# A change to a kernel

A Trainium2 kernel in raw Bass. Each change is traced through the code before it is run; then its result is given, and at the end why.

## The inputs

The reference program's inputs, by name, type and shape:

~~~text
x: float32 [16, 256, 128]
ctx_768: float32 [16, 64, 96]
mask_1x1xSxS2_bk0: bool [1, 1, 256, 64]
g_xattn: float32 [4]
g_ffn: float32 [4]
L0_xattn_Wq: float32 [128, 512]
L0_xattn_Wk: float32 [96, 512]
L0_xattn_Wv: float32 [96, 512]
L0_xattn_Wo: float32 [512, 128]
L0_xattn_bo: float32 [128]
L0_ffn_gate_w: float32 [8, 128]
L0_ffn_down_w: float32 [8, 64, 128]
L0_ffn_down_b: float32 [8, 64]
L0_ffn_up_w: float32 [8, 128, 64]
L0_ffn_up_b: float32 [8, 128]
L1_xattn_wq: float32 [128, 128]
L1_xattn_bq: float32 [128]
L1_xattn_wk: float32 [96, 128]
L1_xattn_bk: float32 [128]
L1_xattn_wv: float32 [96, 128]
L1_xattn_bv: float32 [128]
L1_xattn_wo: float32 [128, 128]
L1_xattn_bo: float32 [128]
L1_ffn_router_w: float32 [128, 8]
L1_ffn_router_b: float32 [8]
L1_ffn_we_gate: float32 [8, 128, 128]
L1_ffn_we_up: float32 [8, 128, 128]
L1_ffn_we_down: float32 [8, 128, 128]
L2_xattn_Wq: float32 [128, 1024]
L2_xattn_Wk: float32 [96, 1024]
L2_xattn_Wv: float32 [96, 1024]
L2_xattn_Wo: float32 [1024, 128]
L2_xattn_bo: float32 [128]
L2_ffn_gate_w: float32 [8, 128]
L2_ffn_gate_bias: float32 [8]
L2_ffn_w1: float32 [8, 128, 128]
L2_ffn_w3: float32 [8, 128, 128]
L2_ffn_w2: float32 [8, 128, 128]
L2_ffn_sw1: float32 [256, 128]
L2_ffn_sw3: float32 [256, 128]
L2_ffn_sw2: float32 [128, 256]
L3_xattn_ln_gamma: float32 [128]
L3_xattn_ln_beta: float32 [128]
L3_xattn_Wq: float32 [128, 1024]
L3_xattn_Wkv: float32 [96, 2048]
L3_xattn_Wo: float32 [1024, 128]
L3_xattn_bo: float32 [128]
L3_ffn_clip_x: float32 [1]
L3_ffn_clip_down: float32 [1]
L3_ffn_w_gate: float32 [352, 128]
L3_ffn_w_up: float32 [352, 128]
L3_ffn_w_down: float32 [128, 352]
~~~

## The kernel

This version passes the check below. Parts that the changes do not touch are left out, as marked.

~~~python
from contextlib import ExitStack
import concourse.bass as bass
from concourse import mybir
F32 = mybir.dt.float32
BF16 = mybir.dt.bfloat16
F32R = mybir.dt.float32r
U8 = mybir.dt.uint8
ALU = mybir.AluOpType
ACT = mybir.ActivationFunctionType
AX = mybir.AxisListType
ds = bass.ds
P = 128
BATCHES = 16
SEQ = 256
D = 128
KEYS = 64
DC = 96
TILES = BATCHES * SEQ // P
BANK = 512
GROUPS = TILES // 4
EPS = 1e-5
EXPERTS = 8
UP0 = 2 * EXPERTS * P
MAGIC = 12582912.0
QMAX = 127.0
NEG = -1e30
BIG = 3e38
# ... lines 28 to 41 left out
ATTN = []
for _l, (_heads, _dh, _rows) in enumerate([(8, 64, DC), (16, 8, DC + 1), (16, 64, DC), (16, 64, DC)]):
    ATTN.append(Layer(_l, _heads, _dh, _rows, ATTN[:]))
FIRST, LAST = -5, 36
OPENING = (-5, -4, -3)
OPENING_EXPERT = {0: -5, 2: -4, 4: -3}
class Signals:
    def __init__(self, sem):
# ... lines 50 to 59 left out
        self.f3_loaded = sem("f3_loaded")
        self.consts_made = sem("consts_made")
        self.consts2 = sem("consts2")
        self.tg_made = sem("tg_made")
# ... lines 64 to 71 left out
        self.n_evac = sem("n_evac")
# ... lines 73 to 171 left out
def opening(step):
    for t in OPENING:
        step(t, t % 4, t // 4)
def beside(step, t, between):
    step(t, t % 4, t // 4, between)
def steps(eng, step):
    for t in range(OPENING[-1] + 1, 4):
        step(t, t % 4, t // 4)
    with eng.Fori(1, 6) as i:
        for r in range(4):
            step(4 * i + r, r, i)
    for t in range(24, LAST):
        step(t, t % 4, t // 4)
def is_tile(n):
    return not isinstance(n, int) or 0 <= n < TILES
def is_pair(n):
    return not isinstance(n, int) or 0 <= n < BATCHES // 2
def is_batch(b):
    return not isinstance(b, int) or 0 <= b < BATCHES
def done(eng, sem, n):
    if not isinstance(n, int) or n >= 0:
        eng.wait_ge(sem, n + 1)
def link(eng, sm, count):
    def step_done(ins):
        count[0] += 1
        ins.then_inc(sm, 1)
        eng.wait_ge(sm, count[0])
    return step_done
def flamingo_program(nc, io):
    with ExitStack() as ctx:
        def sb(name, shape, dt=F32):
            return ctx.enter_context(nc.sbuf_tensor(name, shape, dt))
        def ps(name, shape, dt=F32):
            return ctx.enter_context(nc.psum_tensor(name, shape, dt))
        def sem(name):
            return ctx.enter_context(nc.semaphore(name))
        S = [ps("S0", [P, 1024]), ps("S1", [P, 1024])]
        PT = ps("PT", [P, 1024])
        GV = ps("GV", [P, BANK])
        OX = ps("OX", [P, BANK])
        halves = lambda t: (t[:, 0:BANK], t[:, BANK:2 * BANK])
        m_banks = [halves(PT), halves(S[0])]
        n_banks = [(GV[:, :], OX[:, :]), halves(S[1])]
        def wT_bank(c):
            return halves(S[1 - c // 2 % 2])[c % 2]
# ... lines 217 to 221 left out
        G = arena[:, 4096:8192].rearrange("p (n c) -> p n c", n=4)
        V = arena[:, 8192:10240].rearrange("p (n c) -> p n c", n=2)
# ... lines 224 to 230 left out
        M = sb("M", [P, 16, D])
        N = sb("N", [P, 16, D])
        ctx_b = sb("ctx_b", [P, 2, KEYS])
        ident = sb("ident", [P, P])
        ident_bf = sb("ident_bf", [P, P], BF16)
        ones = sb("ones", [P, P])
        neg_half = sb("neg_half", [P, 1])
        eps = sb("eps", [P, 1])
# ... lines 239 to 339 left out
            def load(dst, src, sm):
                sp.dma_start(dst, src).then_inc(sm, 16)
# ... lines 342 to 404 left out
        W_LOADS = [64, 160, 224, 288]
        @block.gpsimd
        def _(pool):
            pool.memset(ident[:, :], 0.0).then_inc(s.consts_made, 1)
            pool.memset(ones[:, :], 1.0).then_inc(s.consts_made, 1)
            pool.memset(neg_half[:, :], -0.5).then_inc(s.consts_made, 1)
            pool.memset(eps[:, :], EPS).then_inc(s.consts_made, 1)
            pool.memset(magic[:, :], MAGIC).then_inc(s.consts_made, 1)
            pool.memset(neg_magic[:, :], -MAGIC).then_inc(s.consts_made, 1)
            pool.memset(hmask[:, :], 1.0).then_inc(s.consts_made, 1)
            pool.memset(q_in[:, :, :, :], 0.0).then_inc(s.consts_made, 1)
            pool.iota(rev[:, :], pattern=[[-1, 8]], base=8, channel_multiplier=0,
                      allow_small_or_imprecise_dtypes=True).then_inc(s.consts_made, 1)
            pool.wait_ge(s.consts_made, 9)
            pool.affine_select(out=ident[:, :], in_=ident[:, :], compare_op=ALU.not_equal, fill=1.0, base=0,
                               pattern=[[-1, P]], channel_multiplier=1).then_inc(s.consts2, 1)
# ... lines 421 to 426 left out
            def attention(a):
                steps_of_layer = sum(TILES * (1 if b.l != 3 else 6) for b in ATTN[:a.l])
                per = 6 if a.l == 3 else 1
                def step(t, r, i, between=None):
                    T = a.tile0 + t
                    b = 2 * i + (r + 3) // 2
                    if r % 2 == 1 and is_batch(b):
                        par = ((r + 3) // 2) % 2
                        done(pool, s.v_done, a.fill0 + a.halves * (b - 2) + a.halves - 1)
                        pool.tensor_copy(ctx_b[0:DC + 1, par, :], ctxT[0:DC + 1, ds(b * KEYS, KEYS)]).then_inc(s.ctx_b_done, 1)
                    n = t + 4
                    if is_tile(n):
                        j = r
                        done(pool, s.mv_done, a.tile0 + n)
                        pool.tensor_tensor(rstd[:, j, 0:1], mv[:, j, 1:2], eps[:, :], ALU.add).then_inc(s.rstd_step, 1)
                        pool.wait_ge(s.rstd_step, steps_of_layer + per * n + 1)
                        if a.l != 3:
                            pool.tensor_tensor(rstd[:, j, 1:2], rstd[:, j, 0:1], neg_half[:, :], ALU.pow).then_inc(s.rstd_done, 1)
                        else:
                            pool.tensor_tensor(rstd[:, j, 2:3], rstd[:, j, 0:1], neg_half[:, :], ALU.pow).then_inc(s.rstd_step, 1)
                            pool.wait_ge(s.rstd_step, steps_of_layer + per * n + 2)
                            pool.tensor_tensor(rstd[:, j, 3:4], mv[:, j, 1:2], rstd[:, j, 2:3], ALU.mult).then_inc(s.rstd_step, 1)
                            pool.wait_ge(s.rstd_step, steps_of_layer + per * n + 3)
                            pool.tensor_tensor(rstd[:, j, 3:4], rstd[:, j, 3:4], rstd[:, j, 2:3], ALU.mult).then_inc(s.rstd_step, 1)
                            pool.wait_ge(s.rstd_step, steps_of_layer + per * n + 4)
                            pool.tensor_tensor(rstd[:, j, 3:4], rstd[:, j, 3:4], eps[:, :], ALU.add).then_inc(s.rstd_step, 1)
                            pool.wait_ge(s.rstd_step, steps_of_layer + per * n + 5)
                            pool.tensor_tensor(rstd[:, j, 3:4], rstd[:, j, 3:4], neg_half[:, :], ALU.pow).then_inc(s.rstd_step, 1)
                            pool.wait_ge(s.rstd_step, steps_of_layer + per * n + 6)
                            pool.tensor_tensor(rstd[:, j, 1:2], rstd[:, j, 2:3], rstd[:, j, 3:4], ALU.mult).then_inc(s.rstd_done, 1)
                    n, q = t - 1, (r + 3) % 4
                    if is_tile(n):
                        done(pool, s.mv2_done, a.tile0 + n)
                        pool.tensor_tensor(rstd2[:, q, 0:1], mv2[:, q, 1:2], eps[:, :], ALU.add).then_inc(s.rstd2_step, 1)
                        pool.wait_ge(s.rstd2_step, a.tile0 + n + 1)
                        pool.tensor_tensor(rstd2[:, q, 1:2], rstd2[:, q, 0:1], neg_half[:, :], ALU.pow).then_inc(s.rstd2_done, 1)
                    n = t + 1
                    if is_tile(n):
                        done(pool, s.zinv_done, a.tile0 + n)
                        pr = probs[:, (r + 1) % 4, 0:a.H * KEYS].rearrange("p (h k) -> p h k", h=a.H)
                        z = zinv[:, (r + 1) % 2, 0:a.H].unsqueeze(2).to_broadcast([P, a.H, KEYS])
                        pool.tensor_tensor(pr, pr, z, ALU.mult).then_inc(s.probs_done, 1)
                    b = 2 * i + (r + 4) // 2
                    if a.l == 1 and r % 2 == 0 and is_batch(b):
                        par = ((r + 4) // 2) % 2
                        done(pool, s.scores_done, a.tile0 + 2 * b - 3)
                        src = kT[:, ds(b * KEYS, KEYS)].unsqueeze(1).to_broadcast([P, 16, KEYS])
                        msk = hmask[:, :].unsqueeze(2).to_broadcast([P, 16, KEYS])
                        pool.tensor_tensor(G[:, par, :].rearrange("p (h k) -> p h k", h=16), src, msk,
                                           ALU.mult).then_inc(s.kbd_made, 1)
                return step
            def split(high, low, src, sm, n):
                pool.tensor_copy(high, src).then_inc(sm, 1)
                pool.wait_ge(sm, n + 1)
                pool.tensor_tensor(low, src, high.bitcast(F32), ALU.subtract).then_inc(sm, 1)
            def split_tokens(l, g, par):
                split(xh[:, par, :].rearrange("p a t -> p (a t)"), xl[:, par, :].rearrange("p a t -> p (a t)"),
                      xnT[:, ds(g * BANK, BANK)], s.x_split, 2 * (GROUPS * l + g))
            def moe_splits(l):
                E, K0 = ffn_tiles[l], k0[l]
                pool.wait_ge(s.xnT_copied, TILES * l)
                for g in range(2):
                    split_tokens(l, g, slice(g, g + 1))
                with pool.Fori(2, GROUPS) as g:
                    pool.wait_ge(s.gu_done, E * g + (K0 - E))
                    split_tokens(l, g, ds(g % 2, 1))
# ... lines 493 to 538 left out
            def over_partitions(n):
                pool.wait_ge(s.amax_done, n + 1)
                pool.partition_all_reduce(gmax[:, n:n + 1], amax1[:, n:n + 1], P, bass.bass_isa.ReduceOp.max).then_inc(s.gmax_done, 1)
# ... lines 542 to 547 left out
            def add_y(g, r):
                done(pool, s.y_mul, g)
                pool.tensor_tensor(x[:, ds(4 * g, 4), :], y[:, r, :, :], x[:, ds(4 * g, 4), :], ALU.add).then_inc(s.y_done, 1)
# ... lines 551 to 556 left out
        def _(act):
# ... lines 558 to 560 left out
            def gates():
                act.wait_ge(s.gates_loaded, GATES)
                act.activation(tg[:, :], gates_in[:, :], ACT.Tanh).then_inc(s.tg_made, 1)
                act.activation(sig[:, :], clip_in[:, :], ACT.Exp, scale=-1.0).then_inc(s.sig_exp, 1)
                act.wait_ge(s.tg_made, 1)
            def prep(a, between=None):
                K = a.K
                for c in range(a.wchunks):
                    n = a.prep0 + c
                    act.wait_ge(s.wt_done, n + 1)
                    act.activation(wT[:, c, 0:P + 2 * K], wT_bank(c)[:, 0:P + 2 * K], ACT.Copy).then_inc(s.wt_evac, 1)
                if between:
                    between()
                if a.small:
                    for q in range(2):
                        act.wait_ge(s.kT_done, q + 1)
                        act.activation(kT[:, BANK * q:BANK * q + BANK], S[0][:, BANK * q:BANK * q + BANK], ACT.Copy).then_inc(s.m_evac, 1)
                for q in range(a.H // 8):
                    for out, banks, sm, func, scale in ((M, m_banks[q], s.m_evac, ACT.Copy, a.scale),
                                                        (N, n_banks[q], s.n_evac, ACT.Identity, tg[0:K, a.l:a.l + 1])):
                        if out is M and a.small:
                            continue
                        act.wait_ge(s.m_done if out is M else s.mn_done, (a.md0 if out is M else a.mn0) + q + 1)
                        by_parity = out[0:K, 8 * q:8 * q + 8, :].rearrange("p (c e) d -> p e c d", e=2)
                        for e in range(2):
                            ins = act.activation(by_parity[:, e, :, :], banks[e][0:K, :].rearrange("p (c d) -> p c d", d=D), func, scale=scale)
                        ins.then_inc(sm, 1)
            def attention(a):
                routed, rt0 = a.l in (1, 2), TILES * (a.l - 1)
                def step(t, r, i, between=None):
# ... lines 591 to 596 left out
                    if is_tile(n):
# ... lines 598 to 602 left out
                        if a.l == 3:
                            act.activation(dst, OX[:, 0:P], ACT.Identity, scale=ln_g[:, :], bias=ln_b[:, :]).then_inc(s.xT_evac, 1)
                        else:
                            act.activation(dst, OX[:, 0:P], ACT.Copy).then_inc(s.xT_evac, 1)
                    n = t - 3
                    if is_tile(n):
                        done(act, s.xT2_done, a.tile0 + n)
                        dst = xn2T[:, (r + 1) % 2, :] if routed else xnT[:, ds(n * P, P)]
                        act.activation(dst, OX[:, P:2 * P], ACT.Copy, accum_out=token_sum[:, ds(n, 1)] if a.l == 0 else None).then_inc(s.xT2_evac, 1)
                    if routed and is_tile(t - 4):
                        done(act, s.router_done, rt0 + t - 4)
                        act.activation(lg[:, ds(t - 4, 1), :].rearrange("p a e -> p (a e)"), OX[:, 3 * P:3 * P + 8],
                                       ACT.Copy).then_inc(s.router_evac, 1)
                    def filled(k):
# ... lines 617 to 663 left out
            act.wait_ge(s.f0_logits, 1)
            act.activation(lg[0:16, 0, :], OX[0:16, 0:8], ACT.Copy, scale=1.0 / SEQ).then_inc(s.f0_lg, 1)
            act.wait_ge(s.route_step, ROUTE["exp0_ready"])
            act.activation(ra[0:16, 0, :], lg[0:16, 1, :], ACT.Exp).then_inc(s.f0_exp, 1)
            prep(ATTN[1])
            act.wait_ge(s.f0_router_T, 1)
            act.activation(w0T[:, :], OX[0:8, 0:BATCHES], ACT.Copy).then_inc(s.f0_T_evac, 1)
            act.wait_ge(s.f0_cols, 1)
            act.activation(w0col[:, :, :].rearrange("p j b -> p (j b)"), GV[:, 0:64], ACT.Copy).then_inc(s.f0_T_evac, 1)
            act.wait_ge(s.f0_loaded, 64)
            def gelu(g, r):
                for j in range(4):
                    done(act, s.up0_done, 4 * g + j)
                    if j == 0:
                        done(act, s.down0_done, g - 2)
                    act.activation(h0[:, r, j, :], S[j // 2][:, BANK * (j % 2):BANK * (j % 2) + BANK], ACT.Gelu,
                                   bias=db_col[:, j:j + 1]).then_inc(s.act0_done, 1)
# ... lines 681 to 687 left out
                def one(k, e):
                    done(act, s.gu_done, k)
                    done(act, s.hid_done, k - 2)
                    act.activation(silu[:, e % 2, :], S[0][:, BANK * (e % 2):BANK * (e % 2) + BANK], ACT.Silu).then_inc(s.silu_done, 1)
# ... lines 692 to 707 left out
            def second_exp():
                act.wait_ge(s.route_step, ROUTE["exp1_ready"])
                act.activation(r2[:, :], r1[:, :], ACT.Exp).then_inc(s.route_exp, 1)
# ... lines 711 to 731 left out
            def gate3(g):
                act.activation(xnT[:, ds(g * BANK, BANK)], xnT[:, ds(g * BANK, BANK)], ACT.Identity,
                               scale=sx[:, 1:2], bias=magic[:, :]).then_inc(s.x_scaled, 1)
            def integers_x(g):
                if isinstance(g, int) and g < 2:
                    act.wait_ge(s.x01_clamped, g + 1)
                else:
                    done(act, s.xq_clamped, g - 2)
                act.activation(xq[:, ds(g, 1), :].rearrange("p a t -> p (a t)"), xnT[:, ds(g * BANK, BANK)], ACT.Identity,
                               bias=neg_magic[:, :]).then_inc(s.xq_made, 1)
            def silu_of(g, c):
                done(act, s.gu3_done, 3 * g + c)
                done(act, s.h3_done, 3 * (g - 1) + c)
                src = S[0][:, BANK * c:BANK * c + BANK] if c < 2 else PT[:, 0:BANK]
                act.activation(silu3[:, c, :], src, ACT.Silu, scale=gscale[:, c:c + 1]).then_inc(s.silu3_done, 1)
            def group3(g):
                for c in range(3):
                    silu_of(g, c)
                if not isinstance(g, int) or g + 3 < GROUPS:
                    gate3(g + 3)
                if not isinstance(g, int) or g + 2 < GROUPS:
                    integers_x(g + 2)
# ... lines 754 to 763 left out
            def scale_h2(g):
                hv = hid3[:, 2, g * BANK:(g + 1) * BANK]
                act.activation(hv, hv, ACT.Identity, scale=sx[:, 3:4], bias=magic[:, :]).then_inc(s.h2_scaled, 1)
            def integers_h(g):
                done(act, s.h_scaled, g)
                done(act, s.h2_scaled, g)
                done(act, s.down3_done, g - 2)
                act.activation(hq[:, g % 2, :, :], hid3[:, :, g * BANK:(g + 1) * BANK], ACT.Identity, bias=neg_magic[:, :]).then_inc(s.hq_made, 1)
# ... lines 772 to 778 left out
        def _(dve):
            dve.memset(ctxT[DC:P, :], 1.0).then_inc(s.ctx_ones, 1)
            def prep(a):
                if a.l:
                    dve.wait_ge(s.add_row_made, 2 * a.l)
                dve.tensor_scalar(add_row[:, :], bo_in[:, a.l, :], tg[:, a.l:a.l + 1], 1.0 / a.H, ALU.mult, ALU.mult).then_inc(s.add_row_made, 1)
                dve.wait_ge(s.add_row_made, 2 * a.l + 1)
                row = N[DC:DC + 1, 0:a.H, :]
                bias = add_row[DC:DC + 1, :].unsqueeze(1).to_broadcast([1, a.H, D])
                if a.small:
                    dve.wait_ge(s.n_evac, a.mn0 + a.H // 8)
                    dve.tensor_tensor(row, row, bias, ALU.add).then_inc(s.add_row_made, 1)
                else:
                    dve.tensor_copy(row, bias).then_inc(s.add_row_made, 1)
            def attention(a):
                H = a.H
                W = H * KEYS
                def tokens(n):
                    return x[:, ds(n, 1), :].rearrange("p a d -> p (a d)")
                def step(t, r, i, between=None):
                    if is_tile(t - 1):
                        T, xt = a.tile0 + t - 1, tokens(t - 1)
                        dve.wait_ge(s.out_done, T + 1)
                        if a.l == 3:
                            dve.scalar_tensor_tensor(out=xt, in0=OX[:, 2 * P:3 * P], scalar=mask_row[:, (r + 1) % 2:(r + 1) % 2 + 1], in1=xt,
                                                     op0=ALU.add, op1=ALU.add).then_inc(s.x_done, 1)
                        else:
                            dve.tensor_tensor(xt, OX[:, 2 * P:3 * P], xt, ALU.add).then_inc(s.x_done, 1)
                    if is_tile(t + 4):
                        dve.bn_stats(stats[:, r, :], tokens(t + 4)).then_inc(s.stats_done, 1)
# ... lines 809 to 853 left out
                    if is_tile(n):
                        T = a.tile0 + n
# ... lines 856 to 876 left out
            def at(name):
                assert ROUTE[name] == route_count[0], (name, route_count[0])
# ... lines 879 to 928 left out
            def scale0(g, r):
                for j in range(4):
                    done(dve, s.act0_done, 4 * g + j)
                    for q in range(2):
                        hv = h0[:, r, j, 256 * q:256 * q + 256]
                        ins = dve.tensor_scalar(hv, hv, w0col[:, j, ds(2 * g + q, 1)], None, ALU.mult)
                    ins.then_inc(s.gated0_done, 1)
            def add0(g, r):
                done(dve, s.down0_done, g)
                xg = x[:, ds(4 * g, 4), :].rearrange("p t d -> p (t d)")
                dve.tensor_tensor(xg, PT[:, BANK * r:BANK * r + BANK], xg, ALU.add).then_inc(s.x0_done, 1)
            scale0(0, 0)
            scale0(1, 1)
            add0(0, 0)
            prep(ATTN[1])
            dve.wait_ge(s.f3_loaded, 80)
            dve.wait_ge(s.sig_exp, 1)
            q = link(dve, s.q_step, [0])
            q(dve.tensor_reduce(q_max[:, 0:6], q_in[:, 0:2, :, :].rearrange("p a c d -> p (a c) d"), AX.X, ALU.max, apply_absolute_value=True))
            q(dve.tensor_reduce(q_max[:, 6:7], q_in[:, 2, :, :].rearrange("p c d -> p (c d)"), AX.X, ALU.max, apply_absolute_value=True))
            for n in (2, 5):
                q(dve.memset(q_max[96:P, n:n + 1], 1.0))
            q(dve.tensor_scalar(q_max[:, 0:7], q_max[:, 0:7], 1.0 / QMAX, None, ALU.mult))
            q(dve.reciprocal(q_inv[:, 0:7], q_max[:, 0:7]))
            q(dve.tensor_scalar(row_d[:, :], ident[:, :], q_max[:, 6:7], tg[:, 7:8], ALU.mult, ALU.mult))
            q(dve.tensor_scalar(sig[:, :], sig[:, :], 1.0, None, ALU.add))
            q(dve.reciprocal(sig[:, :], sig[:, :]))
            q(dve.tensor_scalar(sig[:, :], sig[:, :], 1.0 / QMAX, None, ALU.mult))
            with dve.Fori(1, 4) as i:
                scale0(2 * i, 0)
                add0(2 * i - 1, 1)
                scale0(2 * i + 1, 1)
                add0(2 * i, 0)
            step1 = attention(ATTN[1])
            opening(step1)
            add0(GROUPS - 1, 1)
            dve.wait_ge(s.x0_done, GROUPS)
            steps(dve, step1)
            def bct(v):
                return v.unsqueeze(2).to_broadcast([P, TILES, 8])
            def moe(l, step):
                E, K0 = ffn_tiles[l], k0[l]
                def product(k, e):
                    done(dve, s.silu_done, k)
                    done(dve, s.down_done, k - 2)
                    dve.tensor_tensor(hid[:, e % 2, :], S[1][:, BANK * (e % 2):BANK * (e % 2) + BANK], silu[:, e % 2, :],
                                      ALU.mult).then_inc(s.hid_done, 1)
                def gather(k, g, e):
                    done(dve, s.down_done, k)
                    done(dve, s.acc_done, k - 1)
                    for q in range(4):
                        xt = x[:, ds(4 * g + q, 1), :].rearrange("p a d -> p (a d)")
                        ins = dve.scalar_tensor_tensor(
                            out=xt, in0=PT[:, BANK * (e % 2) + P * q:BANK * (e % 2) + P * q + P],
                            scalar=gate[:, ds(4 * g + q, 1), e:e + 1].rearrange("p a b -> p (a b)"), in1=xt,
                            op0=ALU.mult, op1=ALU.add)
                    ins.then_inc(s.acc_done, 1)
                product(K0, 0)
                for e in range(E):
                    product(K0 + e + 1, (e + 1) % E)
                    gather(K0 + e, 0, e)
                with dve.Fori(1, GROUPS - 1) as g:
                    for e in range(E):
                        product(E * g + (K0 + e + 1), (e + 1) % E)
                        gather(E * g + (K0 + e), g, e)
                g = GROUPS - 1
                dve.wait_ge(s.acc_done, K0 + E * g)
                for e in range(E):
                    def product_gather():
                        if e + 1 < E:
                            product(K0 + E * g + e + 1, e + 1)
                        gather(K0 + E * g + e, g, e)
                    if e in OPENING_EXPERT:
                        beside(step, OPENING_EXPERT[e], product_gather)
                    else:
                        product_gather()
                dve.wait_ge(s.acc_done, K0 + E * GROUPS)
            dve.wait_ge(s.router_evac, TILES)
            route(dve.tensor_tensor(lg[:, :, :], lg[:, :, :],
                                    router_b[:, :].unsqueeze(1).to_broadcast([P, TILES, 8]), ALU.add))
            top2(TILES, P, lg[:, :, :], ra[:, :, :], rb[:, :, :], oh1[:, :, :], oh2[:, :, :], m1[:, :], m2[:, :], r1[:, :])
            route(dve.tensor_tensor(r1[:, :], m2[:, :], m1[:, :], ALU.subtract))
            at("exp1_ready")
            dve.wait_ge(s.route_exp, 1)
            route(dve.tensor_scalar(r1[:, :], r2[:, :], 1.0, None, ALU.add))
            route(dve.reciprocal(m1[:, :], r1[:, :]))
            route(dve.tensor_tensor(m2[:, :], r2[:, :], m1[:, :], ALU.mult))
            route(dve.tensor_tensor(ra[:, :, :], oh1[:, :, :], bct(m1[:, :]), ALU.mult))
            route(dve.tensor_tensor(rb[:, :, :], oh2[:, :, :], bct(m2[:, :]), ALU.mult))
            route(dve.tensor_tensor(ra[:, :, :], ra[:, :, :], rb[:, :, :], ALU.add))
            route(dve.tensor_scalar(gate[:, :, 0:8], ra[:, :, :], tg[:, 5:6], None, ALU.mult))
            prep(ATTN[2])
            step2 = attention(ATTN[2])
            moe(1, step2)
            steps(dve, step2)
            dve.wait_ge(s.router_evac, 2 * TILES)
            route(dve.tensor_reduce(m1[:, :], lg[:, :, :], AX.X, ALU.max))
            route(dve.tensor_tensor(lg[:, :, :], lg[:, :, :], bct(m1[:, :]), ALU.subtract))
            at("exp2_ready")
            for q in range(5):
                dve.wait_ge(s.w2_evac, q + 1)
                dve.tensor_tensor(w_low[:, BANK * q:BANK * q + BANK], S[0][:, BANK * (q % 2):BANK * (q % 2) + BANK],
                                  w_high[:, BANK * q:BANK * q + BANK].bitcast(F32), ALU.subtract).then_inc(s.w2_low, 1)
            dve.wait_ge(s.route_exp, 2)
            route(dve.tensor_reduce(r1[:, :], ra[:, :, :], AX.X, ALU.add))
            route(dve.reciprocal(r2[:, :], r1[:, :]))
            route(dve.tensor_tensor(gate[:, :, 0:8], ra[:, :, :], bct(r2[:, :]), ALU.mult))
            route(dve.tensor_tensor(lg[:, :, :], gate[:, :, 0:8], gbias[:, :].unsqueeze(1).to_broadcast([P, TILES, 8]), ALU.add))
            top2(TILES, P, lg[:, :, :], ra[:, :, :], rb[:, :, :], oh1[:, :, :], oh2[:, :, :], m1[:, :], m2[:, :], r1[:, :])
            route(dve.tensor_tensor(oh1[:, :, :], oh1[:, :, :], oh2[:, :, :], ALU.add))
            route(dve.tensor_tensor(oh2[:, :, :], gate[:, :, 0:8], oh1[:, :, :], ALU.mult))
            route(dve.tensor_scalar(gate[:, :, 0:8], oh2[:, :, :], tg[:, 6:7], None, ALU.mult))
            route(dve.tensor_copy(gate[:, :, 8:10], tg[:, 6:7].unsqueeze(1).to_broadcast([P, TILES, 2])))
            prep(ATTN[3])
            step3 = attention(ATTN[3])
            moe(2, step3)
            steps(dve, step3)
            q3 = link(dve, s.q3_step, [0])
            dve.wait_ge(s.xT2_evac, 4 * TILES)
            dve.wait_ge(s.amax_x_done, TILES)
            dve.tensor_reduce(amax1[:, 0:1], amax_x[:, :], AX.X, ALU.max).then_inc(s.amax_done, 1)
            dve.wait_ge(s.gmax_done, 1)
            q3(dve.tensor_tensor(sx[:, 0:1], gmax[:, 0:1], sig[:, 0:1], ALU.mult))
            q3(dve.reciprocal(sx[:, 1:2], sx[:, 0:1]))
            q3(dve.tensor_scalar(gscale[:, :], q_max[:, 0:6], sx[:, 0:1], None, ALU.mult))
            assert Q3["x_scale"] == 3
            def clamp(g):
                xg = xnT[:, g * BANK:(g + 1) * BANK]
                done(dve, s.x_scaled, g)
                dve.tensor_scalar(xg, xg, MAGIC + QMAX, MAGIC - QMAX - 1.0, ALU.min, ALU.max).then_inc(s.x01_clamped, 1)
            def product(g, c):
                done(dve, s.silu3_done, 3 * g + c)
                src = S[1][:, BANK * c:BANK * c + BANK] if c < 2 else PT[:, BANK:2 * BANK]
                dve.scalar_tensor_tensor(out=hid3[:, c, ds(g * BANK, BANK)], in0=src, scalar=gscale[:, 3 + c:4 + c],
                                         in1=silu3[:, c, :], op0=ALU.mult, op1=ALU.mult).then_inc(s.h3_done, 1)
            def maximum(g):
                done(dve, s.h3_done, 3 * g + 2)
                dve.tensor_reduce(amax[:, ds(g, 1)], hid3[:, :, ds(g * BANK, BANK)], AX.XY, ALU.max, apply_absolute_value=True).then_inc(s.q3_step, 1)
            clamp(0)
            clamp(1)
            for c in range(3):
                product(0, c)
            with dve.Fori(1, GROUPS) as g:
                product(g, 0)
                maximum(g - 1)
                product(g, 1)
                product(g, 2)
            maximum(GROUPS - 1)
            dve.wait_ge(s.q3_step, 3 + GROUPS)
            dve.tensor_reduce(amax1[:, 1:2], amax[:, 0:GROUPS], AX.X, ALU.max).then_inc(s.amax_done, 1)
            dve.wait_ge(s.gmax_done, 2)
            q3 = link(dve, s.q3_step, [3 + GROUPS])
            q3(dve.tensor_tensor(sx[:, 2:3], gmax[:, 1:2], sig[:, 1:2], ALU.mult))
            q3(dve.reciprocal(sx[:, 3:4], sx[:, 2:3]))
            assert Q3["h_scale"] == 3 + GROUPS + 2
            dve.wait_ge(s.q_evac, 4)
            q3(dve.tensor_scalar(row_scale[:, :], row_scale[:, :], sx[:, 2:3], None, ALU.mult))
            def scale_h(g):
                hv = hid3[:, 0:2, g * BANK:(g + 1) * BANK]
                dve.tensor_scalar(hv, hv, sx[:, 3:4], MAGIC, ALU.mult, ALU.add).then_inc(s.h_scaled, 1)
            def clamp_h(g):
                hv = hq[:, g % 2, :, :]
                done(dve, s.hq_made, g)
                dve.tensor_scalar(hv, hv, QMAX, -QMAX - 1.0, ALU.min, ALU.max).then_inc(s.h_clamped, 1)
            def scale_y(g):
                r = g % 2
                done(dve, s.down3_done, g)
                done(dve, s.y_done, g - 2)
                dve.tensor_tensor(y[:, r, :, :], PT[:, BANK * r:BANK * r + BANK].rearrange("p (t d) -> p t d", d=D),
                                  row_scale[:, :].unsqueeze(1).to_broadcast([P, 4, D]), ALU.mult).then_inc(s.y_mul, 1)
            scale_h(0)
            for g in range(-2, GROUPS):
                if g + 3 < GROUPS:
                    scale_h(g + 3)
                if g >= 0:
                    scale_y(g)
                if g + 2 < GROUPS:
                    clamp_h(g + 2)
        @block.tensor
        def _(pe):
            def mm(out, lhsT, rhs, start=True, stop=True):
                return pe.matmul(out, lhsT, rhs, start=start, stop=stop)
            pe.wait_ge(s.consts2, 4)
            pe.wait_ge(s.ctx_loaded, 16)
            for n in range(8):
                ins = pe.transpose(S[0][0:DC, P * n:P * n + P], ctx_in[:, n, :], ident[:, :])
                if n % 4 == 3:
                    ins.then_inc(s.ctxT_done, 1)
            def prep(a):
                K = a.K
                pe.wait_ge(s.attn_w_loaded, W_LOADS[a.l])
                if a.l == 0:
                    pe.wait_ge(s.ctxT_evac, 2)
                for c in range(a.wchunks):
                    if c >= 4:
                        pe.wait_ge(s.wt_evac, a.prep0 + c - 3)
                    if c == 2 and a.l == 3:
                        pe.wait_ge(s.w2_evac, 8)
                        pe.wait_ge(s.w2_low, 5)
                    o = wT_bank(c)
                    pe.transpose(o[:, 0:P], wq_in[:, c * P:c * P + P], ident[:, :])
                    pe.transpose(o[:, P:P + K], wk_in[0:K, c * P:c * P + P], ident[0:K, 0:K])
                    pe.transpose(o[:, P + K:P + 2 * K], wv_in[0:K, c * P:c * P + P], ident[0:K, 0:K]).then_inc(s.wt_done, 1)
                pe.wait_ge(s.wt_evac, a.prep0 + min(a.wchunks, 4))
                if a.small:
                    for q in range(2):
                        mm(S[0][:, BANK * q:BANK * q + BANK], wk_in[0:K, 0:P], ctxT[0:K, BANK * q:BANK * q + BANK]).then_inc(s.kT_done, 1)
                    pe.wait_ge(s.kvm_made, 1)
                for q in range(a.H // 8):
                    heads = [(h, slice(P * (h // 2 % 4), P * (h // 2 % 4) + P), slice(64 * (h % 2), 64 * (h % 2) + 64))
                             for h in range(8 * q, 8 * q + 8)]
                    if q == 1:
                        pe.wait_ge(s.wt_evac, a.prep0 + a.wchunks)
                    if not a.small:
                        for h, cols, rows in heads:
                            ins = mm(m_banks[q][h % 2][0:K, cols], wT[rows, h // 2, P:P + K], wT[rows, h // 2, 0:P])
                        ins.then_inc(s.m_done, 1)
                    for h, cols, rows in heads:
                        if a.small:
                            ins = mm(n_banks[q][h % 2][0:K, cols], kvm[:, h, :], wo_in[:, 0:P])
                        else:
                            c = h // 2
                            ins = mm(n_banks[q][h % 2][0:K, cols], wT[rows, c, P + K:P + 2 * K], wo_in[rows, c * P:c * P + P])
                    ins.then_inc(s.mn_done, 1)
                pe.wait_ge(s.m_evac, a.mn0 + a.H // 8)
                pe.wait_ge(s.n_evac, a.mn0 + a.H // 8)
            def attention(a):
                H, K = a.H, a.K
                routed, rt0 = a.l in (1, 2), TILES * (a.l - 1)
                def step(t, r, i, between=None):
                    n = t + 2
                    if is_tile(n):
                        T, p = a.tile0 + n, r % 2
                        gb = 2 * i + (r + 2) // 2
                        pe.wait_ge(s.xT_evac, T + 1)
                        done(pe, s.sub_done, T - 2)
                        if a.small:
                            pe.wait_ge(s.q1_evac, n + 1)
                            pe.wait_ge(s.kbd_made, gb + 1)
                        else:
                            pair = i + (r + 2) // 4
                            pe.wait_ge(s.g_evac, a.gfill0 + 2 * a.halves * pair + 2 * a.halves)
                            gs = ds(2 * (pair % 2) + ((r + 2) // 2) % 2, 1)
                        for k in range(a.halves):
                            o = S[p][:, BANK * k:BANK * k + BANK]
                            cols = slice(BANK * k, BANK * k + BANK)
                            if a.small:
                                ins = mm(o, qT[:, p, :], G[:, ((r + 2) // 2) % 2, cols])
                            else:
                                ins = mm(o, xT[:, p, :], G[:, gs, cols].rearrange("p a c -> p (a c)"), stop=a.l != 3)
                            if a.l == 3:
                                ins = mm(o.rearrange("p (h k) -> p h k", h=8), ident_bf[:, :],
                                         mask_add[:, p, :].unsqueeze(1).to_broadcast([P, 8, KEYS]), start=False)
                        ins.then_inc(s.scores_done, 1)
                    if is_tile(t + 3) or is_tile(t - 3) or (routed and is_tile(t - 4)):
                        if isinstance(t, int):
                            done(pe, s.x_done, a.tile0 + min(t - 1, TILES - 1))
                            if not is_tile(t - 1):
                                done(pe, s.xT_evac, a.tile0 + min(t + 2, TILES - 1))
                                done(pe, s.xT2_evac, a.tile0 + max(min(t - 4, TILES - 1), -1))
                                if routed:
                                    done(pe, s.router_evac, rt0 + max(t - 5, -1))
                        else:
                            pe.wait_ge(s.x_done, a.tile0 + t)
                    if routed and is_tile(t - 4):
                        pe.wait_ge(s.xT2_evac, a.tile0 + t - 3)
                        if a.l == 1:
                            pe.wait_ge(s.f1_loaded, 64)
                        mm(OX[:, 3 * P:3 * P + 8], xn2T[:, r % 2, :], router_w[:, :] if a.l == 1 else gwT[:, 1, :]).then_inc(s.router_done, 1)
                    if is_tile(t + 3):
                        pe.wait_ge(s.xn_done, a.tile0 + t + 4)
                        pe.transpose(OX[:, 0:P], xn[:, (r + 3) % 2, :], ident[:, :]).then_inc(s.xT_done, 1)
                    if is_tile(t - 3):
                        pe.wait_ge(s.xn2_done, a.tile0 + t - 2)
                        pe.transpose(OX[:, P:2 * P], xn2[:, (r + 1) % 2, :], ident[:, :]).then_inc(s.xT2_done, 1)
                    def fill(k):
                        if r % 2 == 1:
                            pair, kk = i + (r + 5) // 4, k + (a.halves if r == 1 else 0)
                            if a.small or not is_pair(pair):
                                return
                            if k == 0:
                                done(pe, s.v_evac, a.fill0 + a.halves * (2 * i + (r + 3) // 2) - 1)
                                if isinstance(t, int) and t == FIRST + 2:
                                    done(pe, s.g_evac, a.gfill0 + kk - 1)
                                if a.l == 0:
                                    pe.wait_ge(s.ctxT_evac, 2)
                            else:
                                done(pe, s.g_evac, a.gfill0 + 2 * a.halves * pair + kk - 1)
                            for h in range(4):
                                ins = mm(GV[:, P * h:P * h + P], M[0:K, 4 * kk + h, :], ctxT[0:K, ds(pair * P, P)])
                            ins.then_inc(s.g_done, 1)
                        else:
                            b = 2 * i + (r + 2) // 2
                            if not is_batch(b):
                                return
                            par = ((r + 2) // 2) % 2
                            if k == 0:
                                pe.wait_ge(s.ctx_b_done, BATCHES * a.l + b + 1)
                                m = b + 1 if not isinstance(b, int) else min(b + 1, BATCHES - 1)
                                if a.small:
                                    pe.wait_ge(s.q1_evac, t + 3)
                                else:
                                    done(pe, s.g_evac, a.gfill0 + a.halves * m + a.halves - 1)
                            else:
                                done(pe, s.v_evac, a.fill0 + a.halves * b + k - 1)
                                if a.small:
                                    pe.wait_ge(s.q1_evac, t + 4)
                            rhs = N[0:DC + 1, 8 * k:8 * k + 8, :].rearrange("p (c e) d -> p e c d", e=2)
                            for e in range(2):
                                ins = mm(GV[64 * e:64 * e + 64, :].rearrange("p (c d) -> p c d", d=D), ctx_b[0:DC + 1, par, :], rhs[:, e, :, :])
                            ins.then_inc(s.v_done, 1)
                    if a.halves == 2:
                        fill(0)
                    def turn(k):
                        pe.wait_ge(s.probs_done, a.tile0 + t + 1)
                        done(pe, s.turned_evac, a.half0 + a.halves * (t - 1) + k)
                        for c in range(4):
                            o = BANK * k + P * c
                            ins = pe.transpose(PT[:, o:o + P], probs[:, r, o:o + P], ident[:, :])
                        ins.then_inc(s.turned, 1)
                    def output():
                        vb = 2 * i + r // 2
                        pe.wait_ge(s.v_evac, a.fill0 + a.halves * vb + a.halves)
                        if is_tile(t + 3):
                            pe.wait_ge(s.xT_evac, a.tile0 + t + 4)
                        if is_tile(t - 3):
                            pe.wait_ge(s.xT2_evac, a.tile0 + t - 2)
                        if routed and is_tile(t - 4):
                            pe.wait_ge(s.router_evac, rt0 + t - 3)
                        for c in range(a.C):
                            if c % 4 == 0:
                                done(pe, s.turned_evac, a.half0 + a.halves * t + c // 4)
                            ins = mm(OX[:, 2 * P:3 * P], pT[:, r % 2, P * c:P * c + P], V[:, (r // 2) % 2, P * c:P * c + P],
                                     start=(c == 0), stop=(c == a.C - 1))
                        ins.then_inc(s.out_done, 1)
                    if is_tile(t):
                        turn(0)
                    if is_tile(t) and a.halves == 2:
                        turn(1)
                    if a.small and is_tile(t + 3):
                        pe.wait_ge(s.xT_evac, a.tile0 + t + 4)
                        if r % 2 == 0:
                            done(pe, s.v_evac, a.fill0 + a.halves * (2 * i + (r + 2) // 2))
                        else:
                            done(pe, s.v_evac, a.fill0 + a.halves * (2 * i + (r + 1) // 2) + a.halves - 1)
                        mm(GV[:, 0:P], wq1, xT[:, (r + 3) % 2, :]).then_inc(s.q1_done, 1)
                    if between:
                        between()
                    if not a.small:
                        fill(a.halves - 1)
                    if is_tile(t):
                        output()
                    if a.small:
                        fill(1)
                return step
            prep(ATTN[0])
            pe.wait_ge(s.add_row_made, 2)
            step = attention(ATTN[0])
            opening(step)
            steps(pe, step)
            pe.wait_ge(s.mask_made, 5)
            pe.wait_ge(s.xT2_evac, TILES)
            pe.wait_ge(s.f0_loaded, 64)
            pe.wait_ge(s.small_loaded, SMALL)
            for q in range(2):
                for j in range(4):
                    src = down_in[:, j, :] if q == 0 else up_in[:, j, :]
                    ins = pe.transpose(S[0][:, BANK * q + P * j:BANK * q + P * j + P], src, ident[:, :])
                ins.then_inc(s.w0_done, 1)
            for n in range(2):
                ins = pe.transpose(GV[:, 8 * n:8 * n + 8], gw_in[:, n, :], ident[0:8, 0:8])
            pe.transpose(GV[:, 16:20], db_in[:, :], ident[0:4, 0:4]).then_inc(s.gwT_done, 1)
            pe.wait_ge(s.gwT_evac, 1)
            pe.wait_ge(s.route_step, ROUTE["pooled"])
            mm(OX[0:16, 0:8], pooled[:, :], gwT[:, 0, :]).then_inc(s.f0_logits, 1)
            pe.wait_ge(s.w0_evac, 2)
            pe.wait_ge(s.w0_low, 1)
            pe.wait_ge(s.f0_lg, 1)
            prep(ATTN[1])
            pe.wait_ge(s.route_step, ROUTE["gates0"])
            pe.transpose(OX[0:8, 0:BATCHES], lg[0:16, 2, :], ident[0:16, 0:16]).then_inc(s.f0_router_T, 1)
            pe.wait_ge(s.f0_T_evac, 1)
            pe.wait_ge(s.sel_step, 3)
            for j in range(4):
                ins = mm(GV[:, 16 * j:16 * j + 16], sel_e[:, j, :], w0T[:, :])
            ins.then_inc(s.f0_cols, 1)
            def up0(g, r):
                pe.wait_ge(s.x_split, 2 * g + 2)
                for j in range(4):
                    done(pe, s.act0_done, 4 * (g - 1) + j)
                    o = S[j // 2][:, BANK * (j % 2):BANK * (j % 2) + BANK]
                    cols = slice(UP0 + P * j, UP0 + P * j + P)
                    mm(o, w_low[:, cols], xh[:, r, :], stop=False)
                    mm(o, w_high[:, cols], xl[:, r, :], start=False, stop=False)
                    mm(o, w_high[:, cols], xh[:, r, :], start=False).then_inc(s.up0_done, 1)
            def down0(g, r):
                done(pe, s.gated0_done, 4 * g + 3)
                done(pe, s.x0_done, g - 2)
                for q in range(4):
                    o = PT[:, BANK * r + P * q:BANK * r + P * q + P]
                    for j in range(4):
                        mm(o, h0[:, r, j, P * q:P * q + P], w0[:, 4 + j, :], start=(j == 0), stop=False)
                    ins = mm(o, ones[0:8, :], w0bias[:, ds(2 * g + q // 2, 1), :].rearrange("p a d -> p (a d)"), start=False)
                ins.then_inc(s.down0_done, 1)
            up0(0, 0)
            up0(1, 1)
            pe.wait_ge(s.gates_made, 1)
            down0(0, 0)
            up0(2, 0)
            down0(1, 1)
            up0(3, 1)
            down0(2, 0)
            with pe.Fori(2, 4) as i:
                up0(2 * i, 0)
                down0(2 * i - 1, 1)
                up0(2 * i + 1, 1)
                down0(2 * i, 0)
            down0(GROUPS - 1, 1)
            pe.wait_ge(s.wq1_copied, 1)
            step1 = attention(ATTN[1])
            opening(step1)
            pe.wait_ge(s.x0_done, GROUPS)
            def moe(l, step, down_w):
                E, K0 = ffn_tiles[l], k0[l]
                def gate_up(k, g, e):
                    if e == 0:
                        pe.wait_ge(s.x_split, 2 * GROUPS * l + 2 * g + 2)
                    par = slice(g % 2, g % 2 + 1) if isinstance(g, int) else ds(g % 2, 1)
                    high, low = (v[:, par, :].rearrange("p a t -> p (a t)") for v in (xh, xl))
                    for n, sm in enumerate((s.silu_done, s.hid_done)):
                        done(pe, sm, k - 2)
                        cols = slice(P * (E * n + e), P * (E * n + e) + P)
                        o = S[n][:, BANK * (e % 2):BANK * (e % 2) + BANK]
                        mm(o, w_low[:, cols], high, stop=False)
                        mm(o, w_high[:, cols], low, start=False, stop=False)
                        ins = mm(o, w_high[:, cols], high, start=False)
                    ins.then_inc(s.gu_done, 1)
                def down(k, e):
                    done(pe, s.hid_done, k)
                    done(pe, s.acc_done, k - 2)
                    for q in range(4):
                        o = BANK * (e % 2) + P * q
                        ins = mm(PT[:, o:o + P], hid[:, e % 2, P * q:P * q + P], down_w[:, e, :])
                    ins.then_inc(s.down_done, 1)
                if l == 1:
                    pe.wait_ge(s.w_split, 2)
                gate_up(K0, 0, 0)
                for e in range(E):
                    gate_up(K0 + e + 1, (e + 1) // E, (e + 1) % E)
                    down(K0 + e, e)
                with pe.Fori(1, GROUPS - 1) as g:
                    for e in range(E):
                        gate_up(E * g + (K0 + e + 1), g + (e + 1) // E, (e + 1) % E)
                        down(E * g + (K0 + e), e)
                g = GROUPS - 1
                for e in range(E):
                    def next_gate_up():
                        if e + 1 < E:
                            gate_up(K0 + E * g + e + 1, g, e + 1)
                    if e in OPENING_EXPERT:
                        beside(step, OPENING_EXPERT[e], next_gate_up)
                    else:
                        next_gate_up()
                    down(K0 + E * g + e, e)
            pe.wait_ge(s.add_row_made, 4)
            steps(pe, step1)
            pe.wait_ge(s.router_evac, TILES)
            prep(ATTN[2])
            step2 = attention(ATTN[2])
            moe(1, step2, moe1[:, 2, :, :])
            pe.wait_ge(s.hid_done, k0[2])
            pe.wait_ge(s.add_row_made, 6)
            steps(pe, step2)
            pe.wait_ge(s.f2_loaded, 96)
            for q in range(8):
                if q >= 2:
                    pe.wait_ge(s.w2_evac, q - 1)
                    pe.wait_ge(s.w2_low, min(q - 1, 5))
                for n in range(4 * q, min(30, 4 * q + 4)):
                    o = BANK * (q % 2) + P * (n % 4)
                    ins = pe.transpose(S[0][:, o:o + P], moe2_in[:, n // 10, n % 10, :], ident[:, :])
                ins.then_inc(s.w2_done, 1)
            pe.wait_ge(s.router_evac, 2 * TILES)
            prep(ATTN[3])
            step3 = attention(ATTN[3])
            moe(2, step3, moe2_down)
            pe.wait_ge(s.hid_done, k0[2] + GROUPS * 10)
            pe.wait_ge(s.add_row_made, 8)
            steps(pe, step3)
            pe.wait_ge(s.q_step, Q3["weights"])
            pe.wait_ge(s.q_round, 11)
            for n in range(3):
                if n == 2:
                    pe.wait_ge(s.q_evac, 1)
                for c in range(3):
                    ins = pe.transpose(S[n % 2][:, P * c:P * c + P], q_in[:, n, c, :], ident[:, :])
                ins.then_inc(s.q_done, 1)
            mm(GV[:, 0:D], ones[:, :], row_d[:, :]).then_inc(s.q3_rs, 1)
            pe.wait_ge(s.q_evac, 4)
            def gate_up3(g):
                done(pe, s.xq_made, g)
                rhs = xq[:, ds(g, 1), :].rearrange("p a t -> p (a t)")
                for c in range(3):
                    done(pe, s.silu3_done, 3 * (g - 1) + c)
                    mm(S[0][:, BANK * c:BANK * c + BANK] if c < 2 else PT[:, 0:BANK], wq3[:, 0, c, :], rhs)
                    done(pe, s.h3_done, 3 * (g - 1) + c)
                    mm(S[1][:, BANK * c:BANK * c + BANK] if c < 2 else PT[:, BANK:2 * BANK], wq3[:, 1, c, :], rhs).then_inc(s.gu3_done, 1)
            gate_up3(0)
            with pe.Fori(1, GROUPS) as g:
                gate_up3(g)
            def down3(g, r):
                done(pe, s.h_clamped, g)
                if not isinstance(g, int) or g >= 2:
                    done(pe, s.y_mul, g - 2)
                for q in range(4):
                    for c in range(3):
                        ins = mm(PT[:, BANK * r + P * q:BANK * r + P * q + P], hq[:, r, c, P * q:P * q + P], wq3[:, 2, c, :],
                                 start=(c == 0), stop=(c == 2))
                ins.then_inc(s.down3_done, 1)
            pe.wait_ge(s.h3_done, 3 * GROUPS)
            down3(0, 0)
            down3(1, 1)
            with pe.Fori(1, 4) as i:
                for r in range(2):
                    down3(2 * i + r, r)
GATES = 5 * 16
SMALL = 11 * 16
ROUTE = {"pooled": 1, "exp0_ready": 3, "gates0": 23, "exp1_ready": 36, "exp2_ready": 45}
Q3 = {"inverses": 6, "weights": 10, "x_scale": 3, "h_scale": 3 + GROUPS + 2}
_INS = ["x", "ctx_768", "mask_1x1xSxS2_bk0", "g_xattn", "g_ffn",
        "L0_xattn_Wq", "L0_xattn_Wk", "L0_xattn_Wv", "L0_xattn_Wo", "L0_xattn_bo",
        "L0_ffn_gate_w", "L0_ffn_down_w", "L0_ffn_down_b", "L0_ffn_up_w", "L0_ffn_up_b",
        "L1_xattn_wq", "L1_xattn_bq", "L1_xattn_wk", "L1_xattn_bk", "L1_xattn_wv", "L1_xattn_bv",
        "L1_xattn_wo", "L1_xattn_bo",
        "L1_ffn_router_w", "L1_ffn_router_b", "L1_ffn_we_gate", "L1_ffn_we_up", "L1_ffn_we_down",
        "L2_xattn_Wq", "L2_xattn_Wk", "L2_xattn_Wv", "L2_xattn_Wo", "L2_xattn_bo",
        "L2_ffn_gate_w", "L2_ffn_gate_bias", "L2_ffn_w1", "L2_ffn_w3", "L2_ffn_w2", "L2_ffn_sw1", "L2_ffn_sw3",
        "L2_ffn_sw2",
        "L3_xattn_ln_gamma", "L3_xattn_ln_beta", "L3_xattn_Wq", "L3_xattn_Wkv", "L3_xattn_Wo", "L3_xattn_bo",
        "L3_ffn_clip_x", "L3_ffn_clip_down", "L3_ffn_w_gate", "L3_ffn_w_up", "L3_ffn_w_down"]
def kernel(**inputs):
    import numpy as np
    import concourse.bacc as bacc
    from concourse.bass_utils import run_bass_kernel_spmd
    nc = bacc.Bacc("TRN2", target_bir_lowering=False, num_devices=1)
    arrays, io = {}, {}
    for name in _INS:
        a = np.ascontiguousarray(inputs[name])
        arrays[f"in_{name}"] = a
        io[name] = nc.dram_tensor(f"in_{name}", a.shape, mybir.dt.from_np(a.dtype), kind="ExternalInput").ap()
    io["out"] = nc.dram_tensor("out", (BATCHES, SEQ, D), F32, kind="ExternalOutput").ap()
    flamingo_program(nc, io)
    got = run_bass_kernel_spmd(nc, [arrays], core_ids=[0])
    return got.results[0]["out"]
~~~

## The check

Each version is built for the chip and then run in the instruction-level simulator with its race detector on. The run must end, and the outputs must be finite and agree with the reference within bounds. A version can fail by a data race, a semaphore race, a deadlock, NaN or inf, wrong values, a read of memory that it has not written, or a refusal by the build. The simulator fills memory that was never written with NaN and refuses most reads of bytes that still belong to an earlier tile.

## Change 1, to the kernel above

~~~diff
--- before.py
+++ after.py
@@ -1108,12 +1108,18 @@
         def _(pe):
             def mm(out, lhsT, rhs, start=True, stop=True):
                 return pe.matmul(out, lhsT, rhs, start=start, stop=stop)
+            def keep_busy(count):
+                for _ in range(count):
+                    mm(OX[:, 0:P], ones[:, :], ones[:, :])
+            pe.wait_ge(s.consts_made, 2)
+            keep_busy(WARM_UP)
             pe.wait_ge(s.consts2, 4)
             pe.wait_ge(s.ctx_loaded, 16)
             for n in range(8):
                 ins = pe.transpose(S[0][0:DC, P * n:P * n + P], ctx_in[:, n, :], ident[:, :])
                 if n % 4 == 3:
                     ins.then_inc(s.ctxT_done, 1)
+            keep_busy(4)
             def prep(a):
                 K = a.K
                 pe.wait_ge(s.attn_w_loaded, W_LOADS[a.l])
@@ -1150,6 +1156,8 @@
                             c = h // 2
                             ins = mm(n_banks[q][h % 2][0:K, cols], wT[rows, c, P + K:P + 2 * K], wo_in[rows, c * P:c * P + P])
                     ins.then_inc(s.mn_done, 1)
+                if a.l == 0:
+                    keep_busy(7)
                 pe.wait_ge(s.m_evac, a.mn0 + a.H // 8)
                 pe.wait_ge(s.n_evac, a.mn0 + a.H // 8)
             def attention(a):
@@ -1453,6 +1461,7 @@
                     down3(2 * i + r, r)
 GATES = 5 * 16
 SMALL = 11 * 16
+WARM_UP = 14
 ROUTE = {"pooled": 1, "exp0_ready": 3, "gates0": 23, "exp1_ready": 36, "exp2_ready": 45}
 Q3 = {"inverses": 6, "weights": 10, "x_scale": 3, "h_scale": 3 + GROUPS + 2}
 _INS = ["x", "ctx_768", "mask_1x1xSxS2_bk0", "g_xattn", "g_ffn",
~~~

### Trace

1. The hunks in order.
   - Hunk 1 defines `keep_busy(count)`, which issues fp32 matmuls of `ones` by `ones` into `OX[:, 0:P]`. It adds `pe.wait_ge(s.consts_made, 2)` and `keep_busy(WARM_UP)` ahead of `pe.wait_ge(s.consts2, 4)`, and `keep_busy(4)` after the eight context transposes.
   - Hunk 2 adds `keep_busy(7)` for `a.l == 0` in the PE `prep`, after `.then_inc(s.mn_done, 1)` and before the waits on `m_evac` and `n_evac`.
   - Hunk 3 sets `WARM_UP = 14` at module level. No increment is added anywhere.

2. Is `ones` written when the first filler reads it? Pool issues `pool.memset(ident[:, :], 0.0).then_inc(s.consts_made, 1)`, then `pool.memset(ones[:, :], 1.0).then_inc(s.consts_made, 1)`. Seven more increments follow, and Pool itself waits for 9. The value 2 stands for `ident` and `ones` if completions count in issue order. The Trainium skill (GPSIMD Engine Reference) says an instruction completes only when all eight cores are done, and that each core takes instructions one after another from the broadcast queue. The third memset therefore cannot be complete on all cores before the second is. The printed increments all come from Pool, so 2 covers `ones`. Lines 421 to 426 are not shown, but they come after the wait for 9.

3. Are the operands legal? `lhsT` and `rhs` are [128,128] fp32 in SBUF. The output is 128 fp32 columns, 512 bytes, inside the one 2 KiB bank of `OX`. `mm(GV[:, 0:D], ones[:, :], row_d[:, :])` already has the same shape and dtype. `WARM_UP` is looked up when `kernel` runs, after the module has been read, so the name exists.

4. Do the 14 opening matmuls or the 4 after the context transposes meet another user of `OX`? At that point PE has written only `S[0]`, signalled by `ctxT_done`. The printed first readers of `OX` are ACT's `prep`, which waits for `mn_done`, and the later attention steps. ACT's evacuation of the context is in omitted lines, but its source is `S0`, a different bank. Both filler runs finish before PE's own later writes to `OX`, because matmuls start and complete in program order. Each filler has `start=True`, and so has the first product written to `OX` columns 0 to 127, so no sum is inherited. These two placements close.

5. The third placement is in `prep(ATTN[0])`. The tuple `(8, 64, DC)` gives H = 8, so `range(a.H // 8)` has one trip, q = 0. `n_banks = [(GV[:, :], OX[:, :]), halves(S[1])]` makes the banks `GV` for even heads and `OX` for odd heads. Heads 1, 3, 5, 7 go to `n_banks[0][1]`, with `h // 2 % 4` = 0, 1, 2, 3. Head 1 thus lands in `OX[0:K, 0:128]`, head 3 in columns 128 to 255, and so on. The last product, h = 7, raises `mn_done` to 1 (with `mn0` = 0 for the first layer, as the count implies).

6. Who reads `OX` next? For `out is N`, ACT does `act.wait_ge(s.m_done if out is M else s.mn_done, ... + q + 1)`. With e = 1 it then runs an activation over `banks[1][0:K, :]`, the whole `OX` bank including columns 0 to 127. Only after this e = 1 instruction does `ins.then_inc(sm, 1)` raise `n_evac`.

7. Does anything hold the seven fillers until that read is over? PE's next lines after the increment are `if a.l == 0: keep_busy(7)`, and only then `pe.wait_ge(s.m_evac, a.mn0 + a.H // 8)` and `pe.wait_ge(s.n_evac, a.mn0 + a.H // 8)`. The last wait before the fillers is `pe.wait_ge(s.wt_evac, a.prep0 + min(a.wchunks, 4))`, which comes before the products and says nothing about `n_evac`. The `q == 1` wait does not run. PE's write to `OX[:, 0:P]` and ACT's read of the same bytes follow the same `mn_done` and are unordered.

8. What does the overlap cost? Head 1's block of `N` would be read as 128.0, the sum of 128 products of ones, if a filler lands first. ACT must first evacuate M from `PT` and the even heads from `GV`, so the fillers very likely land before it reads. The Trainium skill (PSUM) also says a TensorE write and a ScalarE read of one bank and quadrant at once raise `PSUM_COLLISION`. The wrong values follow from the unordered pair.

9. Could the new code hang instead? The added wait is met by unconditional Pool memsets, and no count is shifted. A deadlock is not indicated.

10. Weighing: the fillers before the products are closed by PE order and by `consts_made` at 2. The seven after `mn_done` write a bank that ACT has just been told to read, with the guarding `n_evac` wait behind them. No schedule orders that pair, and the race detector should report it ahead of any comparison of values. The forecast is a data race on `OX`.

Verdict before the run: it fails with a data race (chance of passing: 2 in 100).

### Result

The version failed with a data race.

~~~text
PsumBankConflict: PSUM bank conflict (core 0): Activation READ(OX) and the earlier PE WRITE(OX) both use PSUM bank 7, partitions 0-31, and nothing orders them: the earlier instruction is PE instruction #61 and engine Activation is only synchronized with PE instructions through #54.
Prior Instruction I-7740 :  PE Matmult out=[dt.float32@OX_set:[[512, 128], [1, 128]]] in=[dt.float32@ones_set:[[128, 128], [1, 128]], dt.float32@ones_set:[[128, 128], [1, 128]]] start_tensor_calc=True stop_tensor_calc=True tile_size=(128, 128) tile_position=(0, 0) 
Current Instruction I-1562 : ACT Activation out=[dt.float32@N_set+128:[[2048, 96], [256, 4], [1, 128]]] in=[dt.float32@OX_set:[[512, 96], [1, 512]], 0, dt.float32@tg_set:[[8, 96], [1, 1]], 0] func=ActivationFunctionType.Identity  update:S[n_evac]++1
~~~

## Trying a fix

Steps 6 and 7 found it: Activation's READ(OX) knows PE through #54, the product raising `mn_done`; the seven fillers run to #61. A repair that keeps the seven fillers ahead of the `n_evac` wait can use a bank nobody still reads. `S[1]` serves because its `wt_evac` wait precedes the products; filling after `n_evac` would leave the evacuation uncovered.

~~~diff
--- before.py
+++ after.py
@@ -1109,7 +1109,7 @@
             def mm(out, lhsT, rhs, start=True, stop=True):
                 return pe.matmul(out, lhsT, rhs, start=start, stop=stop)
-            def keep_busy(count):
+            def keep_busy(count, bank=OX):
                 for _ in range(count):
-                    mm(OX[:, 0:P], ones[:, :], ones[:, :])
+                    mm(bank[:, 0:P], ones[:, :], ones[:, :])
             pe.wait_ge(s.consts_made, 2)
             keep_busy(WARM_UP)
@@ -1158,5 +1158,5 @@
                     ins.then_inc(s.mn_done, 1)
                 if a.l == 0:
-                    keep_busy(7)
+                    keep_busy(7, S[1])
                 pe.wait_ge(s.m_evac, a.mn0 + a.H // 8)
                 pe.wait_ge(s.n_evac, a.mn0 + a.H // 8)
~~~

Layer 0 likely has four weight chunks, all evacuated before the products, and its M and N products use only `PT`, `GV` and `OX`. The later score matmuls overwrite `S[1]` with `start=True` in PE order before `scores_done`. No count changes. What remains is a left-out reader of `S[1]`, or a complaint about the early `consts_made` wait that the first fault hid; both look unlikely. Chance of passing: 93 in 100.

The patched version passed the check.

The run confirms that the fillers pass the check in `S[1]`, with the waits and counts unchanged; the patched version was not run on a chip. The patch cures the fault: no order is added, and all seven fillers stay ahead of the `n_evac` wait. Nothing of the change is given up. That layer 0 has four weight chunks rests on left-out lines. `S[0]`, whose two banks hold chunks 2 and 3, would be another place if the count is four.

## Why change 1 failed

The deciding rule, one bank and quadrant for only one engine at a time, is in the message and in the Trainium skill (PSUM). Before the change, PE's next write to `OX` stood behind its own wait for `n_evac`, so ACT's read was over by then. On a chip the values could come out wrong when the accesses overlap, or when fillers overwrite head 1's block before the read (not run).

The trace in hindsight. The forecast was right, and steps 5 to 7 decided it. Step 5's `mn0` = 0 rests on left-out lines, but the race does not depend on it. Step 8's order of landing is a likelihood; the message calls the PE write the earlier one and shows that nothing orders the pair. Its 128.0 is the value in the bank, which ACT then scales by `tg` on the way into `N`. The opening and post-transpose fillers that step 4 closed still write `OX` in the patched version, which supports that closing in the simulator.

To carry over. When filler matmuls are added, check whether their bank was just handed to another engine by the increment in front of them, and whether the wait for that engine's evacuation stands before or after the filler.
